# A change to a kernel

A Trainium2 kernel in Tile. Each change is traced through the code before it is run; then its result is given, and at the end why.

## The inputs

The reference program's inputs, by name, type and shape:

~~~text
L0_attn_x: float32 [4, 1024, 256]
L0_attn_w_qkv: float32 [768, 256]
L0_attn_w_proj: float32 [256, 256]
L0_attn_b_proj: float32 [256]
L0_attn_q_gamma: float32 [16]
L0_attn_q_beta: float32 [16]
L0_attn_k_gamma: float32 [16]
L0_attn_k_beta: float32 [16]
L0_ffn_w_gate: int32 [768, 256]
L0_ffn_w_up: int32 [768, 256]
L0_ffn_w_down: int32 [256, 768]
L1_attn_w_qkv: float32 [256, 768]
L1_attn_w_out: float32 [256, 256]
L1_attn_head_scales: float32 [8]
L1_ffn_norm_weight: float32 [256]
L1_ffn_router_weight: float32 [16, 256]
L1_ffn_router_bias: float32 [16]
L1_ffn_fc1_weight: float32 [12, 1024, 256]
L1_ffn_fc1_bias: float32 [12, 1024]
L1_ffn_fc2_weight: float32 [12, 256, 1024]
L1_ffn_fc2_bias: float32 [12, 256]
L1_ffn_constant_vectors: float32 [2, 256]
~~~

## The kernel

This version passes the check below. Parts that the changes do not touch are left out, as marked.

~~~python
from contextlib import ExitStack
import numpy as np
import concourse.bass as bass
import concourse.tile as tile
from concourse import mybir
from concourse._compat import with_exitstack
from concourse.masks import make_identity
F32 = mybir.dt.float32
BF16 = mybir.dt.bfloat16
I32 = mybir.dt.int32
AF = mybir.ActivationFunctionType
ALU = mybir.AluOpType
AX = mybir.AxisListType
PSUM = bass.MemoryType.PSUM
DRAM = bass.MemoryType.DRAM
P = 128
B, S, C = 4, 1024, 256
N = B * S
NT = N // P
TB = S // P
H0, D0, G0 = 16, 16, 4
H1, D1, G1 = 8, 32, 2
FF0 = 768
# ... lines 24 to 26 left out
NCOL = NSLOT // P
# ... lines 28 to 30 left out
def postln_layers_kernel(ctx: ExitStack, tc: tile.TileContext, a: dict, out: bass.AP):
    nc = tc.nc
    const = ctx.enter_context(tc.tile_pool(name="const", bufs=1))
    dram = ctx.enter_context(tc.tile_pool(name="dram", bufs=1, space=DRAM))
# ... lines 35 to 41 left out
    neg_half = const.tile([P, 1], F32, name="neg_half")
    nc.gpsimd.memset(neg_half, -0.5)
# ... lines 44 to 49 left out
    x_d = dram.tile([N, C], F32, name="x_d")
    xn_d = dram.tile([N, C], F32, name="xn_d")
    x_rows = x_d.rearrange("(p t) d -> p t d", t=NT)
    xn_rows = xn_d.rearrange("(p t) d -> p t d", t=NT)
    lg = const.tile([P, NT, E], F32, name="lg")
    def transpose_to(dst, src, pool, name):
        n = dst.shape[1]
        pt = pool.tile([P, 512], F32, tag="m", name=name)
        for i in range(n):
            nc.tensor.transpose(pt[:, i * P : (i + 1) * P], src(i), ident)
        nc.any.tensor_copy(dst, pt[:, : n * P].rearrange("p (n q) -> p n q", n=n))
    def inv_std(work, var, n, name):
        rs = work.tile([P, n], F32, tag="rstd", bufs=4, name=f"rs_{name}")
        nc.gpsimd.tensor_scalar(rs, var, 1e-5, None, ALU.add)
        nc.gpsimd.tensor_tensor(rs, rs, neg_half.to_broadcast([P, n]), ALU.pow)
        return rs
    def normalise(x, mean, rs):
        nc.vector.tensor_scalar(x, x, mean, rs, ALU.subtract, ALU.mult)
    with ExitStack() as main:
        ps_big = main.enter_context(tc.tile_pool(name="ps_big", bufs=3, space=PSUM))
        ps_av = main.enter_context(tc.tile_pool(name="ps_av", bufs=1, space=PSUM))
# ... lines 71 to 77 stand in the diff
            return ps_m.tile([P, 512], F32, tag="m", name=name)
        def load_xin(b, j, name):
            t = act.tile([P, 2, 256], F32, tag="xin", bufs=2, name=f"xin{name}_{b}_{j}")
            lo = b * S + j * 256
            nc.sync.dma_start(t, a["xT"][:, lo : lo + 256].rearrange("(c p) n -> p c n", p=P))
            return t
        w0 = wp.tile([P, 2, 3 * C], F32, name="w0")
        for c in range(2):
            nc.sync.dma_start(w0[:, c], a["w0qkv"][c * P : (c + 1) * P, :])
        cosT = act.tile([P, TB, D0], F32, tag="tmp", bufs=2, name="cosT")
        nc.scalar.dma_start(cosT, a["cos"].rearrange("(t p) d -> p t d", p=P))
        sinT = act.tile([P, TB, D0], F32, tag="tmp", bufs=2, name="sinT")
        nc.scalar.dma_start(sinT, a["sin"].rearrange("(t p) d -> p t d", p=P))
        gam = act.tile([P, 2, D0], F32, tag="avs", bufs=2, name="gam")
        nc.scalar.dma_start(gam.rearrange("p s d -> p (s d)"), a["gamma"].partition_broadcast(P))
        bet = act.tile([P, 2, D0], F32, tag="avs", bufs=2, name="bet")
        nc.scalar.dma_start(bet.rearrange("p s d -> p (s d)"), a["beta"].partition_broadcast(P))
        wsum0 = act.tile([P, 32], F32, tag="hT", bufs=1, name="wsum0")
        for c in range(2):
            w3 = w0[:, c, 0 : 2 * C].rearrange("p (h d) -> p h d", h=32)
            nc.vector.tensor_reduce(wsum0, w3, AX.X, ALU.add)
            nc.vector.tensor_scalar_mul(wsum0, wsum0, -1.0 / D0)
            nc.vector.tensor_tensor(w3, w3, wsum0.unsqueeze(2).to_broadcast([P, 32, D0]), ALU.add)
        half = D0 // 2
        swaps = ((slice(0, half), slice(half, D0)), (slice(half, D0), slice(0, half)))
        gc, gs, bt = [], [], []
        for s in range(2):
            k = float(D0) ** -0.5 if s == 0 else 1.0
            c_, s_, b_ = [wp.tile([P, TB, D0], F32, name=f"rope_{n}_{s}") for n in ("gc", "gs", "bt")]
            x_ = act.tile([P, TB, D0], F32, tag="tmpz", bufs=1, name=f"rope_x_{s}")
            for dst, vec, m in ((c_, gam, k * D0**0.5), (b_, bet, k)):
                nc.vector.tensor_tensor(dst, cosT, vec[:, s : s + 1, :].to_broadcast([P, TB, D0]), ALU.mult)
                nc.vector.tensor_scalar_mul(dst, dst, m)
            for dst, vec, m in ((s_, gam, k * D0**0.5), (x_, bet, k)):
                for to, of in swaps:
                    nc.vector.tensor_tensor(
                        dst[:, :, to], sinT[:, :, to], vec[:, s : s + 1, of].to_broadcast([P, TB, half]), ALU.mult
                    )
                nc.vector.tensor_scalar_mul(dst, dst, m)
            nc.vector.tensor_tensor(b_, b_, x_, ALU.add)
            gc.append(c_)
            gs.append(s_)
            bt.append(b_)
        tokq = []
        for i in range(2):
            tok = act.tile([P, TB, 4, 32], F32, name=f"tokq_{i}")
            nc.gpsimd.memset(tok, 0.0)
            tokq.append(tok)
        tokk = act.tile([P, TB, 4, 32], F32, name="tokk")
        nc.vector.memset(tokk, 0.0)
        nc.vector.memset(tokk[:, :, :, 16:17], 1.0)
        va0 = act.tile([P, TB, H0, 32], F32, name="va0")
# ... lines 130 to 133 left out
        def project_qk(b, pr, first=False):
            def piece(j, big):
                if j == 0:
                    heads[b, pr] = (
                        act.tile([P, TB, 2, 8, D0], F32, tag="xr", bufs=1, name=f"xr_{b}_{pr}"),
                        act.tile([P, TB, 2, 8], F32, tag="ss", bufs=1, name=f"ss_{b}_{pr}"),
                    )
                xr, ss = heads[b, pr]
                xin = load_xin(b, j, f"k{pr}")
                ps = bank(f"qk0_{b}_{pr}_{j}", big)
                for i in range(2):
                    for c in range(2):
                        nc.tensor.matmul(
                            ps[:, i * 256 : (i + 1) * 256],
                            xin[:, c, i * P : (i + 1) * P],
                            w0[:, c, pr * 256 : (pr + 1) * 256],
                            start=c == 0,
                            stop=c == 1,
# ... lines 152 to 174 stand in the diff
                xin = load_xin(b, j, "v")
                ps = bank(f"v0_{b}_{j}", big)
                for i in range(2):
                    for c in range(2):
                        nc.tensor.matmul(
                            ps[:, i * 256 : (i + 1) * 256],
                            xin[:, c, i * P : (i + 1) * P],
                            w0[:, c, 512:768],
                            start=c == 0,
                            stop=c == 1,
                        )
                nc.scalar.copy(va0[:, 2 * j : 2 * j + 2, :, 0:D0], ps.rearrange("p (t h d) -> p t h d", t=2, h=H0))
            return [lambda big, j=j: piece(j, big) for j in range(4)]
        class Maxima:
            def __init__(self, b, g, engines):
# ... lines 190 to 214 stand in the diff
                for i in range(4):
                    nc.tensor.transpose(
                        pt[:, i * P : (i + 1) * P], src[:, 4 * u + i].rearrange("p h d -> p (h d)"), ident
                    )
                nc.scalar.copy((self.kT if s else self.qT)[:, u * 512 : (u + 1) * 512], pt)
            def pair(self, i, hp):
                t, u = i // 2, i % 2
                sc = ps_big.tile([P, 2, 512], F32, tag="big", name=f"mx0_{self.b}_{self.g}_{t}_{u}_{hp}")
                for j in range(2):
                    r = slice(64 * hp + 32 * j, 64 * hp + 32 * j + 32)
# ... lines 225 to 227 left out
                        self.kT[r, u * 512 : (u + 1) * 512],
                        start=True,
                        stop=True,
                    )
# ... lines 232 to 243 stand in the diff
            def pair(self, i, hp):
                qb, kt = i // 8, i % 8
                sc = ps_big.tile([P, 2, 512], F32, tag="big", name=f"sc0_{self.b}_{self.g}_{i}_{hp}")
                for j in range(2):
                    r = slice(64 * hp + 32 * j, 64 * hp + 32 * j + 32)
# ... lines 249 to 260 left out
            def values(self, i):
# ... lines 262 to 264 left out
                for h in range(4):
                    nc.tensor.matmul(
# ... lines 267 to 270 left out
                        stop=kt == TB - 1,
                    )
                if kt == TB - 1:
                    self.avs[qb] = act.tile([P, 512], F32, tag="avs", bufs=2, name=f"avs0_{self.b}_{self.g}_{qb}")
                    nc.scalar.copy(self.avs[qb], self.av)
            def unload(self, qb, big=False):
                pt = bank(f"pto_{self.b}_{self.g}_{qb}", big)
                for t in range(4):
                    nc.tensor.transpose(pt[:, t * P : (t + 1) * P], self.avs[qb][:, t * P : (t + 1) * P], ident)
                p4 = pt.rearrange("p (t h d) -> p t h d", t=4, h=4)
                rc = act.tile([P, 4, 4], F32, tag="rc", bufs=2, name=f"rc_{self.b}_{self.g}_{qb}")
                nc.vector.reciprocal(rc, p4[:, :, :, D0])
                nc.vector.tensor_tensor(
                    self.oq[:, 4 * qb : 4 * qb + 4, 64 * self.g : 64 * self.g + 64].rearrange(
                        "p t (h d) -> p t h d", h=4
                    ),
                    p4[:, :, :, 0:D0],
                    rc.unsqueeze(3).to_broadcast([P, 4, 4, D0]),
                    ALU.mult,
                )
        xs = {}
        def load_x(b):
# ... lines 293 to 301 stand in the diff
            x, mv = xs[b, t], mvs[b]
            nc.vector.tensor_tensor(x, ps, x, ALU.add)
            st = act.tile([P, 6], F32, tag="bnst", bufs=4, name=f"st_{name}_{b}_{t}")
# ... lines 305 to 313 stand in the diff
                if c == 0:
                    oTs[h] = act.tile([P, 2, 512], F32, tag="hT", bufs=1, name=f"oT{name}_{b}_{h}")
                pt = bank(f"pt{name}_{b}_{h}_{c}", big)
                for i in range(4):
                    nc.tensor.transpose(
                        pt[:, i * P : (i + 1) * P], oqs[b][:, 4 * h + i, c * P : (c + 1) * P], ident
                    )
                nc.scalar.copy(oTs[h][:, c, :], pt)
            def project(j, big):
                ps = bank(f"pp{name}_{b}_{j}", big)
                for i in range(2):
                    q = slice((2 * j + i) % 4 * P, ((2 * j + i) % 4 + 1) * P)
# ... lines 326 to 330 left out
                    add_residual(b, 2 * j + i, ps[:, i * 256 : (i + 1) * 256], name)
            out = []
            for h in range(2):
                out += [lambda big, h=h, c=c: turn(h, c, big) for c in range(2)]
# ... lines 335 to 340 stand in the diff
                for i in range(2):
                    o = (2 * c + i) * P
                    nc.tensor.transpose(pt[:, o : o + P], xs[b, 2 * j + i][:, c * P : (c + 1) * P], ident)
            nc.scalar.copy(d.rearrange("p c n -> p (c n)"), pt)
            return d
        def ffn0(b):
            xT, hT = {}, {}
            def turn(j, big):
                xT[j] = turn_x(b, j, "f", big)
            def gate_up(j, f, big):
                if f == 0:
                    hT[j] = act.tile([P, FF0 // P, 256], F32, tag="hT", bufs=1, name=f"hT_{b}_{j}")
                ps = bank(f"gu_{b}_{j}_{f}", big)
                for i, w in enumerate((wg, wu)):
                    for c in range(2):
                        nc.tensor.matmul(
                            ps[:, i * 256 : (i + 1) * 256],
                            w[:, c, f * P : (f + 1) * P],
                            xT[j][:, c, :],
                            start=c == 0,
                            stop=c == 1,
                        )
                sg = act.tile([P, 256], F32, tag="sg", bufs=1, name=f"sg_{b}_{j}_{f}")
                nc.scalar.activation(sg, ps[:, 0:256], AF.Tanh, scale=0.5)
                nc.vector.scalar_tensor_tensor(sg, sg, 1.0, ps[:, 0:256], ALU.add, ALU.mult)
                nc.vector.tensor_tensor(hT[j][:, f, :], ps[:, 256:512], sg, ALU.mult)
            def down(j, i, big):
                dn = bank(f"dn_{b}_{j}_{i}", big)
                for f in range(FF0 // P):
                    nc.tensor.matmul(
                        dn[:, :C],
                        hT[j][:, f, i * P : (i + 1) * P],
                        wd[:, f, :],
                        start=f == 0,
                        stop=f == FF0 // P - 1,
                    )
                add_residual(b, 2 * j + i, dn[:, :C], "f")
            out = [lambda big: turn(0, big)]
            for j in range(4):
                out += [lambda big, j=j, f=f: gate_up(j, f, big) for f in range(FF0 // P)]
                if j < 3:
                    out.append(lambda big, j=j: turn(j + 1, big))
# ... lines 383 to 389 stand in the diff
                for i in range(2):
                    st = act.tile([P, 6], F32, tag="bnst", bufs=4, name=f"st_r_{b}_{j}_{i}")
                    nc.vector.bn_stats(st, xs[b, 2 * j + i])
# ... lines 393 to 418 stand in the diff
                        )
                nc.vector.tensor_tensor(
                    lg[:, t0 : t0 + 2, :],
                    pl[:, : 2 * E].rearrange("p (t e) -> p t e", t=2),
# ... lines 423 to 429 stand in the diff
            def turn(j, big):
                if j == 0:
                    for g in range(G1):
                        qTs[b, g] = act.tile([P, S], F32, tag="q1", bufs=G1, name=f"qT1_{b}_{g}")
                        kTs[b, g] = act.tile([P, S], F32, tag="k1", bufs=G1, name=f"kT1_{b}_{g}")
                    va1[b] = act.tile([P, TB, C], F32, tag="va1", bufs=1, name=f"va1_{b}")
                xT[j] = turn_x(b, j, "a", big)
            def piece(j, s, big):
                ps = bank(f"p1_{b}_{j}_{s}", big)
                for i in range(2):
                    for c in range(2):
                        if s == 2:
                            lhs, rhs = xT[j][:, c, i * P : (i + 1) * P], w1v[:, c, :]
                        else:
                            lhs, rhs = (w1qf, w1k)[s][:, c, i * P : (i + 1) * P], xT[j][:, c, :]
                        nc.tensor.matmul(ps[:, i * 256 : (i + 1) * 256], lhs, rhs, start=c == 0, stop=c == 1)
                if s == 2:
                    nc.scalar.copy(va1[b][:, 2 * j : 2 * j + 2, :].rearrange("p t c -> p (t c)"), ps)
                else:
                    for g in range(G1):
                        to = (qTs, kTs)[s][b, g][:, j * 256 : (j + 1) * 256]
                        nc.scalar.copy(to, ps[:, g * 256 : (g + 1) * 256])
            out = []
            for j in range(4):
                out.append(lambda big, j=j: turn(j, big))
                out += [lambda big, j=j, s=s: piece(j, s, big) for s in range(3)]
            return out
        mx_units = [(t, u) for t in range(TB) for u in range(1 + t // 4)]
        sc_units = [(qb, kt) for qb in range(2) for kt in range(4 * qb + 4)]
        class Maxima1:
            def __init__(self, b, g):
                self.b, self.g = b, g
                self.part = act.tile([P, TB, 2, 4], F32, tag="part", bufs=3, name=f"part1_{b}_{g}")
                self.nmT = act.tile([P, S], BF16, tag="nmT", bufs=2, name=f"nmT_{b}_{g}")
            def unit(self, i):
# ... lines 465 to 469 left out
                    ps_big.tile([P, 2, 512], F32, tag="big", name=f"mx1_{self.b}_{self.g}_{t}_{u}_{hp}")
                    for hp in range(2)
                ]
                for h in range(4):
                    r = slice(32 * h, 32 * h + 32)
# ... lines 475 to 484 left out
                for hp in range(2):
                    nc.vector.tensor_reduce(
                        self.part[:, t, u, 2 * hp : 2 * hp + 2], scs[hp][:, :, :n], AX.X, ALU.max, negate=True
                    )
            def split(self, u):
                ts = slice(4 * u, 4 * u + 4)
                m = self.part[:, ts, 0, :]
# ... lines 492 to 497 left out
            def turn(self, u):
                pt = ps_big.tile([P, 2 * S], BF16, tag="big", name=f"ptm_{self.b}_{self.g}_{u}")
                for i in range(4):
                    nc.tensor.transpose(
                        pt[:, i * P : (i + 1) * P], nm3[:, i].rearrange("p h d -> p (h d)"), ident_h
                    )
                nc.vector.tensor_copy(self.nmT[:, u * 512 : (u + 1) * 512], pt[:, :512])
        class Attend1:
            def __init__(self, m, oq):
                self.m, self.oq, self.b, self.g, self.pes, self.avs = m, oq, m.b, m.g, {}, {}
            def scores(self, i):
# ... lines 509 to 511 left out
                    ps_big.tile([P, 2, 512], F32, tag="big", name=f"sc1_{self.b}_{self.g}_{i}_{hp}")
# ... lines 513 to 527 left out
                for hp in range(2):
# ... lines 529 to 541 left out
                    pes.append(pe)
# ... lines 543 to 566 left out
            def unload(self, qb):
                pt = ps_big.tile([P, 2, 512], F32, tag="big", name=f"pto1_{self.b}_{self.g}_{qb}")
                for k in range(2):
                    for t in range(4):
                        q = slice(t * P, (t + 1) * P)
                        nc.tensor.transpose(pt[:, k, q], self.avs[qb, k][:, q], ident)
                p5 = pt.rearrange("p k (t h d) -> p k t h d", t=4, h=4)
                rc = act.tile([P, 4, 4], F32, tag="rc", bufs=2, name=f"rc1_{self.b}_{self.g}_{qb}")
                nc.vector.reciprocal(rc, p5[:, 1, :, :, 0])
                nc.vector.tensor_tensor(
                    self.oq[:, 4 * qb : 4 * qb + 4, P * self.g : P * self.g + P].rearrange(
                        "p t (h d) -> p t h d", h=4
                    ),
                    p5[:, 0],
                    rc.unsqueeze(3).to_broadcast([P, 4, 4, D1]),
                    ALU.mult,
                )
        groups = {}
        oq0, oq1, ends = {}, {}, {}
        both_pool = (nc.gpsimd, nc.gpsimd)
        def first_units(b):
            oq0[b] = act.tile([P, TB, C], F32, tag="oq", bufs=2, name=f"oq0_{b}")
            last = None
            for g in range(G0):
                n = 4 * b + g
                at = Attend(groups[n], oq0[b])
                mx = groups.get(n + 1)
                for i in range(16):
                    for hp in range(2):
                        exp = at.pair(i, hp)
                        red = mx.pair(i, 1 - hp) if mx is not None else None
                        exp()
                        if red is not None:
                            red()
                        if hp == 0:
                            if i > 0:
# ... lines 603 to 622 stand in the diff
            def end(big):
                last.unload(1, big)
            ends[b] = end
        def second_units(b):
            oq1[b] = act.tile([P, TB, C], F32, tag="oq", bufs=2, name=f"oq1_{b}")
            now = Maxima1(b, 0)
            for i in range(12):
# ... lines 630 to 632 left out
                if i == 5:
                    now.turn(0)
                if i == 11:
                    now.split(1)
                yield
            last = None
            for g in range(G1):
                nxt = Maxima1(b, g + 1) if g + 1 < G1 else None
                at = Attend1(now, oq1[b])
                for i in range(12):
                    at.scores(i)
                    if i > 0:
                        at.values(i - 1)
                    elif last is not None:
                        last.values(11)
                    if i == 1:
                        now.turn(1)
                        if last is not None:
                            last.unload(1)
                    if nxt is not None:
# ... lines 653 to 655 left out
                        if i == 5:
                            nxt.turn(0)
                        if i == 11:
                            nxt.split(1)
                    if i == 6:
                        at.unload(0)
                    yield
                last, now = at, nxt
            last.values(11)
            last.unload(1)
        def weave(units, n, pieces, big, mid=(), at=0):
# ... lines 667 to 672 stand in the diff
                    continue
                left = len(pieces)
                while left and (done < total * (u + 1) // n):
                    pieces.pop(0)(big)
# ... lines 677 to 687 stand in the diff
        b0p = wp.tile([P, C], F32, name="b0p")
        nc.scalar.dma_start(b0p, a["b0p"].partition_broadcast(P))
        w0p = wp.tile([P, 2, C], F32, name="w0p")
# ... lines 691 to 703 stand in the diff
        w1k = wp.tile([P, 2, C], F32, name="w1k")
        nc.scalar.dma_start(w1k, a["w1k"].rearrange("(c p) f -> p c f", p=P))
        w1v = wp.tile([P, 2, C], F32, name="w1v")
        nc.scalar.dma_start(w1v, a["w1v"].rearrange("(c p) f -> p c f", p=P))
        w1o = wp.tile([P, 2, C], F32, name="w1o")
        nc.scalar.dma_start(w1o, a["w1o"].rearrange("(c p) f -> p c f", p=P))
        dirs = wp.tile([P, H1, 3], F32, name="dirs")
        nc.scalar.dma_start(dirs.rearrange("p h d -> p (h d)"), a["dirs"].partition_broadcast(P))
# ... lines 712 to 721 stand in the diff
            nc.vector.tensor_scalar_mul(w1q[:, c], w1q[:, c], float(D1) ** -0.5)
            nc.vector.tensor_tensor(w1q[:, c, :, 0:3], w1q[:, c, :, 0:3], wdir, ALU.add)
        wr = wp.tile([P, 2, E], F32, name="wr")
        nc.scalar.dma_start(wr, a["wr"].rearrange("(c p) e -> p c e", p=P))
        rb = wp.tile([P, E], F32, name="rb")
# ... lines 727 to 757 stand in the diff
                second_units(b - 1), 36, first_end(b) + project_qk(b + 1, 1) + project_v(b + 1) + ffn[:cut], True
            )
            weave(
                first_units(b + 1),
                64,
# ... lines 763 to 774 stand in the diff
    mw = ctx.enter_context(tc.tile_pool(name="mw", bufs=1))
    mo = ctx.enter_context(tc.tile_pool(name="mo", bufs=1))
    def load_expert(e):
        f1 = mw.tile([P, 2, FF1], F32, tag="f1", bufs=2, name=f"f1_{e}")
        nc.sync.dma_start(f1, a["fc1"][e].rearrange("(c p) f -> p c f", p=P))
        f2 = mw.tile([P, FF1 // P, C], F32, tag="f2", bufs=2, name=f"f2_{e}")
        nc.scalar.dma_start(f2, a["fc2"][e].rearrange("(c p) f -> p c f", p=P))
        return f1, f2
    cv = mw.tile([P, 2, C], F32, name="cv")
# ... lines 784 to 786 left out
    b2 = mw.tile([P, EM, C], F32, name="b2")
    nc.sync.dma_start(b2.rearrange("p e c -> p (e c)"), a["b2"].partition_broadcast(P))
    loaded = [load_expert(0)]
    before = mw.tile([P, P], F32, name="before")
# ... lines 791 to 796 left out
    eidx_i = mw.tile([P, E], I32, name="eidx_i")
# ... lines 798 to 800 left out
    tok_i = mw.tile([P, NT], I32, name="tok_i")
    nc.gpsimd.iota(tok_i, pattern=[[1, NT]], base=0, channel_multiplier=NT)
    trash_i = mw.tile([P, 1], I32, name="trash_i")
# ... lines 804 to 809 left out
    zeros = mw.tile([P, C], F32, name="zeros")
    nc.gpsimd.memset(zeros, 0.0)
    zeros_i = mw.tile([P, NCOL + 1], I32, name="zeros_i")
    nc.gpsimd.memset(zeros_i, 0)
    tabs = []
    for j in range(NTAB):
        tb = dram.tile([NSLOT + P, 1], I32, name=f"tab_{j}")
        nc.sync.dma_start(tb.rearrange("(p f) o -> p (f o)", p=P), zeros_i)
        tabs.append(tb)
    eo_d = dram.tile([NSLOT + P, C], F32, name="eo_d")
    nc.sync.dma_start(eo_d[NSLOT : NSLOT + P, :], zeros)
    xall = mo.tile([P, NT, C], F32, name="xall")
    xn = mo.tile([P, NT, C], F32, name="xn")
    for t in range(0, NT, 8):
        nc.sync.dma_start(xn[:, t : t + 8, :], xn_rows[:, t : t + 8, :])
        nc.sync.dma_start(xall[:, t : t + 8, :], x_rows[:, t : t + 8, :])
    xs = [xall[:, t] for t in range(NT)]
    def over_e(v):
        return v.unsqueeze(2).to_broadcast([P, NT, E])
    eidx_b = eidx.unsqueeze(1).to_broadcast([P, NT, E])
    red = mo.tile([P, NT], F32, name="red")
    nc.vector.tensor_reduce(red, lg, AX.X, ALU.max)
    nc.vector.tensor_tensor(lg, lg, over_e(red), ALU.subtract)
    nc.scalar.activation(lg, lg, AF.Exp)
    nc.vector.tensor_reduce(red, lg, AX.X, ALU.add)
    nc.vector.reciprocal(red, red)
    nc.vector.tensor_tensor(lg, lg, over_e(red), ALU.mult)
# ... lines 837 to 874 left out
    wk, slots = [], []
# ... lines 876 to 913 left out
    src = mo.tile([P, NCOL], I32, name="src")
    with nc.allow_low_precision(reason="sums of one row number and zeros, below 2^24"):
        nc.vector.tensor_reduce(src, tabv.rearrange("p j c -> p c j"), AX.X, ALU.add)
    gs = mo.tile([P, NT], F32, name="gs")
# ... lines 918 to 938 left out
    for e in range(EM):
# ... lines 940 to 952 left out
        hT = mo.tile([P, FF1 // P, CAP], F32, tag="hTm", bufs=2, name=f"hTm_{e}")
        for f in range(0, FF1 // P, 2):
            ph = ps_big.tile([P, S], F32, tag="big", name=f"ph_{e}_{f}")
# ... lines 956 to 982 left out
    GRP = 8
    for t0 in range(0, NT, GRP):
        mv = mo.tile([P, GRP, 2], F32, tag="mvo", bufs=2, name=f"mvo_{t0}")
        for t in range(t0, t0 + GRP):
# ... lines 987 to 996 left out
            st = mo.tile([P, 6], F32, tag="bnst", bufs=4, name=f"st_o_{t}")
            nc.vector.bn_stats(st, xs[t])
            nc.vector.bn_aggr(mv[:, t - t0], st)
        rs = inv_std(mo, mv[:, :, 1], GRP, f"o_{t0}")
# ... lines 1001 to 1003 left out
def _arrays(i):
# ... lines 1005 to 1010 left out
    dirs = np.array([[(h >> 2 & 1) * 2 - 1, (h >> 1 & 1) * 2 - 1, (h & 1) * 2 - 1] for h in range(H1)], f)
    dirs = (dirs / np.sqrt(f(3.0))).astype(f)
# ... lines 1013 to 1058 left out
~~~

## The check

Each version is built for the chip and then run in the instruction-level simulator with its race detector on. The run must end, and the outputs must be finite and agree with the reference within bounds. A version can fail by a data race, a semaphore race, a deadlock, NaN or inf, wrong values, a read of memory that it has not written, or a refusal by the build. The simulator fills memory that was never written with NaN and refuses most reads of bytes that still belong to an earlier tile. Tile gives a tile its slot at its first write; tiles of one tag take their slots in the order in which the code first writes them, while other ready work may be reordered; a deadlock over slots is found when the kernel is built.

## Change 1, to the kernel above

~~~diff
--- before.py
+++ after.py
@@ -71,7 +71,20 @@
         ps_m = main.enter_context(tc.tile_pool(name="ps_m", bufs=1, space=PSUM))
         wp = main.enter_context(tc.tile_pool(name="wp", bufs=1))
         act = main.enter_context(tc.tile_pool(name="act", bufs=1))
-        main.enter_context(tc.manual_schedule(engines={mybir.EngineType.PE}))
+        main.enter_context(tc.manual_schedule())
+        due = []
+        now_at = [0]
+        def later(n, fn):
+            due.append((now_at[0] + n, fn))
+        def tick():
+            now_at[0] += 1
+            run = [f for at, f in due if at <= now_at[0]]
+            due[:] = [d for d in due if d[0] > now_at[0]]
+            for f in run:
+                f()
+        def flush():
+            while due:
+                tick()
         def bank(name, big):
             if big:
                 return ps_big.tile([P, 2, 512], F32, tag="big", name=name)[:, 0, :]
@@ -152,23 +165,32 @@
                         )
                 x = xr[:, 2 * j : 2 * j + 2].rearrange("p t s h d -> p (t s h d)")
                 nc.scalar.copy(x, ps)
-                sq = act.tile([P, 512], F32, tag="sq", bufs=1, name=f"sq0_{b}_{pr}_{j}")
-                nc.gpsimd.tensor_tensor(sq, x, x, ALU.mult)
-                nc.vector.tensor_reduce(
-                    ss[:, 2 * j : 2 * j + 2].rearrange("p t s h -> p (t s h)"),
-                    sq.rearrange("p (h d) -> p h d", d=D0),
-                    AX.X,
-                    ALU.add,
-                )
-                if j == 3:
-                    flat = ss.rearrange("p t s h -> p (t s h)")
-                    if first:
+                part = ss[:, 2 * j : 2 * j + 2].rearrange("p t s h -> p (t s h)")
+                def squares():
+                    sq = act.tile([P, 512], F32, tag="sq", bufs=1, name=f"sq0_{b}_{pr}_{j}")
+                    nc.gpsimd.tensor_tensor(sq, x, x, ALU.mult)
+                    def sums():
+                        nc.vector.tensor_reduce(part, sq.rearrange("p (h d) -> p h d", d=D0), AX.X, ALU.add)
+                    return sums
+                def roots(k):
+                    p = part[:, 16 * k : 16 * k + 16]
+                    if k == 0:
+                        nc.gpsimd.tensor_scalar(part, part, D0 * 1e-6, None, ALU.add)
+                    nc.gpsimd.tensor_tensor(p, p, neg_half.to_broadcast([P, 16]), ALU.pow)
+                if first:
+                    squares()()
+                    if j == 3:
+                        flat = ss.rearrange("p t s h -> p (t s h)")
                         nc.vector.tensor_scalar_add(flat, flat, D0 * 1e-6)
                         nc.scalar.activation(flat, flat, AF.Sqrt)
                         nc.vector.reciprocal(flat, flat)
-                    else:
-                        nc.gpsimd.tensor_scalar(flat, flat, D0 * 1e-6, None, ALU.add)
-                        nc.gpsimd.tensor_tensor(flat, flat, neg_half.to_broadcast([P, TB * 16]), ALU.pow)
+                else:
+                    def start():
+                        sums = squares()
+                        later(1, sums)
+                    later(1, start)
+                    for k in range(2):
+                        later(3 + k, lambda k=k: roots(k))
             return [lambda big, j=j: piece(j, big) for j in range(4)]
         def project_v(b):
             def piece(j, big):
@@ -190,25 +212,39 @@
                 self.b, self.g, self.tok = b, g, tokq[g % 2]
                 xr, ss = heads[b, g // 2]
                 hs = slice(4 * (g % 2), 4 * (g % 2) + 4)
-                engines[0].memset(self.tok[:, :, :, 16:17], 0.0)
-                for s, u in ((0, 0), (0, 1), (1, 0), (1, 1)):
+                def over_heads(v, ts):
+                    return v[:, ts, :].unsqueeze(2).to_broadcast([P, 4, 4, v.shape[-1]])
+                def rotate(s, u):
                     eng, to_tok = engines[s], (self.tok, tokk)[s]
                     ts = slice(4 * u, 4 * u + 4)
                     x = xr[:, ts, s, hs, :]
                     y = act.tile([P, 4, 4, D0], F32, tag="tmp", bufs=2, name=f"y0_{b}_{g}_{s}_{u}")
                     z = act.tile([P, 4, 4, D0], F32, tag="tmpz", bufs=1, name=f"z0_{b}_{g}_{s}_{u}")
-                    def over_heads(v):
-                        return v[:, ts, :].unsqueeze(2).to_broadcast([P, 4, 4, v.shape[-1]])
+                    if (s, u) == (0, 0):
+                        eng.memset(self.tok[:, :, :, 16:17], 0.0)
                     for to, of in swaps:
-                        eng.tensor_tensor(z[:, :, :, to], x[:, :, :, of], over_heads(gs[s][:, :, to]), ALU.mult)
-                    eng.tensor_tensor(y, x, over_heads(gc[s]), ALU.mult)
+                        eng.tensor_tensor(z[:, :, :, to], x[:, :, :, of], over_heads(gs[s][:, :, to], ts), ALU.mult)
+                        yield
+                    eng.tensor_tensor(y, x, over_heads(gc[s], ts), ALU.mult)
+                    yield
                     eng.tensor_tensor(y, y, z, ALU.add)
-                    r = ss[:, ts, s, hs].unsqueeze(3).to_broadcast([P, 4, 4, D0])
-                    eng.tensor_tensor(y, y, r, ALU.mult)
-                    eng.tensor_tensor(to_tok[:, ts, :, 0:D0], y, over_heads(bt[s]), ALU.add)
+                    yield
+                    eng.tensor_tensor(y, y, ss[:, ts, s, hs].unsqueeze(3).to_broadcast([P, 4, 4, D0]), ALU.mult)
+                    yield
+                    eng.tensor_tensor(to_tok[:, ts, :, 0:D0], y, over_heads(bt[s], ts), ALU.add)
+                    yield
+                def steps():
+                    for s, u in ((0, 0), (1, 0), (0, 1), (1, 1)):
+                        yield from rotate(s, u)
+                self.left = steps()
                 self.part = act.tile([P, TB, 2, 4], F32, tag="part", bufs=3, name=f"part0_{b}_{g}")
                 self.qT = act.tile([P, S], F32, tag="qT", bufs=3, name=f"qT0_{b}_{g}")
                 self.kT = act.tile([P, S], F32, tag="kT", bufs=3, name=f"kT0_{b}_{g}")
+            def rotate(self, n=None):
+                while n is None or n > 0:
+                    if next(self.left, self) is self:
+                        return
+                    n = n if n is None else n - 1
             def turn(self, s, u, big=False, name=""):
                 pt = bank(f"pt{s}_{self.b}_{self.g}_{u}{name}", big)
                 src = tokk if s else self.tok
@@ -232,12 +268,11 @@
                 return lambda: nc.vector.tensor_reduce(
                     self.part[:, t, u, 2 * hp : 2 * hp + 2], sc, AX.X, ALU.max, negate=True
                 )
-            def close(self, u, big=False):
+            def close(self, u):
                 ts = slice(4 * u, 4 * u + 4)
                 nc.vector.tensor_tensor(
                     self.tok[:, ts, :, 16], self.part[:, ts, 0, :], self.part[:, ts, 1, :], ALU.min
                 )
-                self.turn(0, u, big, "a")
         class Attend:
             def __init__(self, m, oq):
                 self.m, self.oq, self.b, self.g, self.pes, self.avs = m, oq, m.b, m.g, {}, {}
@@ -293,9 +328,9 @@
             for t in range(TB):
                 x = act.tile([P, C], F32, tag="x", bufs=2 * TB, name=f"x_{b}_{t}")
                 nc.sync.dma_start(x, a["x"][(b * TB + t) * P : (b * TB + t + 1) * P, :])
-                nc.gpsimd.tensor_tensor(x, x, b0p, ALU.add)
                 xs[b, t] = x
-        mvs = {}
+                later(4 + t, lambda x=x: nc.gpsimd.tensor_tensor(x, x, b0p, ALU.add))
+        mvs, open_rows = {}, set()
         def add_residual(b, t, ps, name):
             if t % 2 == 0:
                 mvs[b] = act.tile([P, 2, 2], F32, tag="mv", bufs=4, name=f"mv_{name}_{b}_{t}")
@@ -305,9 +340,16 @@
             nc.vector.bn_stats(st, x)
             nc.vector.bn_aggr(mv[:, t % 2], st)
             if t % 2:
-                rs = inv_std(act, mv[:, :, 1], 2, f"{name}_{b}_{t}")
-                for i in range(2):
-                    normalise(xs[b, t - 1 + i], mv[:, i, 0:1], rs[:, i : i + 1])
+                key = (b, t // 2)
+                def root():
+                    rs = inv_std(act, mv[:, :, 1], 2, f"{name}_{b}_{t}")
+                    def rows():
+                        for i in range(2):
+                            normalise(xs[b, t - 1 + i], mv[:, i, 0:1], rs[:, i : i + 1])
+                        open_rows.discard(key)
+                    later(1, rows)
+                open_rows.add(key)
+                later(1, root)
         def out_project(b, oqs, w, name):
             oTs = {}
             def turn(h, c, big):
@@ -335,6 +377,7 @@
                 out += [lambda big, j=j: project(j, big) for j in (2 * h, 2 * h + 1)]
             return out
         def turn_x(b, j, name, big):
+            assert (b, j) not in open_rows
             d = act.tile([P, 2, 256], F32, tag="xT", bufs=2, name=f"xT{name}_{b}_{j}")
             pt = bank(f"ptx{name}_{b}_{j}", big)
             for c in range(2):
@@ -383,7 +426,9 @@
                 out += [lambda big, j=j, i=i: down(j, i, big) for i in range(2)]
             return out
         def route(b):
-            def piece(j, big):
+            xns, xnT = {}, {}
+            def stats(j, big):
+                assert (b, j) not in open_rows
                 t0 = b * TB + 2 * j
                 ms = act.tile([P, 2], F32, tag="ms", bufs=2, name=f"ms_{b}_{j}")
                 mv = act.tile([P, 2, 2], F32, tag="mv", bufs=4, name=f"mvr_{b}_{j}")
@@ -393,26 +438,35 @@
                     nc.vector.bn_aggr(mv[:, i], st)
                 nc.vector.tensor_tensor(ms, mv[:, :, 0], mv[:, :, 0], ALU.mult)
                 nc.vector.tensor_tensor(ms, ms, mv[:, :, 1], ALU.add)
-                rr = inv_std(act, ms, 2, f"rms_{b}_{j}")
-                xn = act.tile([P, 2, C], F32, tag="xn", bufs=1, name=f"xn_{b}_{j}")
-                for i in range(2):
-                    x = xs[b, 2 * j + i]
-                    nc.vector.scalar_tensor_tensor(xn[:, i], x, rr[:, i : i + 1], nw, ALU.mult, ALU.mult)
-                    nc.sync.dma_start(x_rows[:, t0 + i, :], x)
-                nc.sync.dma_start(xn_rows[:, t0 : t0 + 2, :], xn)
-                d = act.tile([P, 2, 256], F32, tag="xT", bufs=2, name=f"xnT_{b}_{j}")
+                def root():
+                    rr = inv_std(act, ms, 2, f"rms_{b}_{j}")
+                    def rows():
+                        xn = act.tile([P, 2, C], F32, tag="xn", bufs=1, name=f"xn_{b}_{j}")
+                        xns[j] = xn
+                        for i in range(2):
+                            x = xs[b, 2 * j + i]
+                            nc.vector.scalar_tensor_tensor(xn[:, i], x, rr[:, i : i + 1], nw, ALU.mult, ALU.mult)
+                            nc.sync.dma_start(x_rows[:, t0 + i, :], x)
+                        nc.sync.dma_start(xn_rows[:, t0 : t0 + 2, :], xn)
+                    later(1, rows)
+                later(1, root)
+            def turn(j, big):
+                xn = xns[j]
+                xnT[j] = d = act.tile([P, 2, 256], F32, tag="xT", bufs=2, name=f"xnT_{b}_{j}")
                 pt = bank(f"ptn_{b}_{j}", big)
                 for c in range(2):
                     for i in range(2):
                         o = (2 * c + i) * P
                         nc.tensor.transpose(pt[:, o : o + P], xn[:, i, c * P : (c + 1) * P], ident)
                 nc.scalar.copy(d.rearrange("p c n -> p (c n)"), pt)
+            def logits(j, big):
+                t0 = b * TB + 2 * j
                 pl = bank(f"pl_{b}_{j}", big)
                 for i in range(2):
                     for c in range(2):
                         nc.tensor.matmul(
                             pl[:, i * E : (i + 1) * E],
-                            d[:, c, i * P : (i + 1) * P],
+                            xnT[j][:, c, i * P : (i + 1) * P],
                             wr[:, c, :],
                             start=c == 0,
                             stop=c == 1,
@@ -423,7 +477,15 @@
                     rb.unsqueeze(1).to_broadcast([P, 2, E]),
                     ALU.add,
                 )
-            return [lambda big, j=j: piece(j, big) for j in range(4)]
+            st, tu, lo = [
+                [lambda big, j=j, f=f: f(j, big) for j in range(4)] for f in (stats, turn, logits)
+            ]
+            out = [st[0], wait, wait, tu[0]]
+            for j in range(1, 4):
+                out += [st[j], lo[j - 1], wait, tu[j]]
+            return out + [lo[3]]
+        def wait(big):
+            pass
         qTs, kTs, va1 = {}, {}, {}
         def project1(b):
             xT = {}
@@ -603,20 +665,25 @@
                                 at.values(i - 1)
                             elif last is not None:
                                 last.values(15)
-                    if i == 2:
+                            if i == 3:
+                                groups[n].turn(0, 1, name="a")
+                            if i == 5 and last is not None:
+                                last.unload(1)
+                            if i == 10 and mx is not None:
+                                mx.turn(0, 0, name="a")
+                            if i == 11:
+                                at.unload(0)
+                            if i >= 12 and n + 2 in groups:
+                                groups[n + 2].turn((i - 12) // 2, i % 2)
+                    if i == 0:
                         groups[n].close(1)
-                    if i == 3 and last is not None:
-                        last.unload(1)
-                    if i == (8 if g == 2 else 2):
-                        if n + 2 < G0 * B:
-                            nb, ng = divmod(n + 2, G0)
-                            groups[n + 2] = Maxima(nb, ng, both_pool)
-                    if i == 9 and mx is not None:
+                    if i == 3 and n + 2 < G0 * B:
+                        nb, ng = divmod(n + 2, G0)
+                        groups[n + 2] = Maxima(nb, ng, both_pool)
+                    if i >= 4 and n + 2 in groups:
+                        groups[n + 2].rotate(4)
+                    if i == 8 and mx is not None:
                         mx.close(0)
-                    if i == 10:
-                        at.unload(0)
-                    if i >= 12 and n + 2 in groups:
-                        groups[n + 2].turn((i - 12) // 2, i % 2)
                     yield
                 last = at
             last.values(15)
@@ -667,6 +734,7 @@
             mid = list(mid)
             done, total = 0, len(pieces) + len(mid)
             for u, _ in enumerate(units):
+                tick()
                 if u >= at and mid:
                     mid.pop(0)(big)
                     done += 1
@@ -677,11 +745,14 @@
                     done, left = done + 1, left - 1
             for piece in pieces:
                 piece(big)
+                tick()
         def straight(pieces):
             for k, piece in enumerate(pieces):
                 piece(k % 3 != 0)
+                tick()
         straight(project_qk(0, 0, first=True))
         groups[0] = Maxima(0, 0, (nc.gpsimd, nc.vector))
+        groups[0].rotate()
         for k in range(4):
             groups[0].turn(k // 2, k % 2, big=k % 2 == 0)
         groups[1] = Maxima(0, 1, both_pool)
@@ -691,13 +762,17 @@
         nc.scalar.dma_start(w0p, a["w0p"].rearrange("(c p) f -> p c f", p=P))
         def dequant(src, name, n, scale):
             w = wp.tile([P, n, 2 * FF0 // n], F32, name=name)
-            for u in range(2):
-                cs = slice(u * n // 2, (u + 1) * n // 2)
-                wi = act.tile([P, n // 2, 2 * FF0 // n], I32, tag="pe", bufs=4, name=f"{name}_i{u}")
-                nc.scalar.dma_start(wi, a[src].rearrange("(c p) f -> p c f", p=P)[:, cs, :])
-                nc.gpsimd.tensor_copy(w[:, cs, :], wi)
-            nc.vector.tensor_scalar_mul(w, w, scale)
-            return w
+            parts = []
+            def load():
+                wi = act.tile([P, n, 2 * FF0 // n], I32, tag="hT", bufs=1, name=f"{name}_i")
+                nc.sync.dma_start(wi, a[src].rearrange("(c p) f -> p c f", p=P))
+                parts.append(wi.rearrange("p c f -> p (c f)"))
+            def convert(k):
+                cs = slice(k * FF0 // 2, (k + 1) * FF0 // 2)
+                wf = w.rearrange("p c f -> p (c f)")[:, cs]
+                nc.gpsimd.tensor_copy(wf, parts[0][:, cs])
+                later(1, lambda: nc.vector.tensor_scalar_mul(wf, wf, scale))
+            return w, [load, None] + [lambda k=k: convert(k) for k in range(4)]
         w1q = wp.tile([P, 2, H1, D1], F32, name="w1q")
         nc.scalar.dma_start(w1q.rearrange("p c h d -> p c (h d)"), a["w1q"].rearrange("(c p) f -> p c f", p=P))
         w1qf = w1q.rearrange("p c h d -> p c (h d)")
@@ -712,10 +787,11 @@
         hsc = wp.tile([P, H1], F32, name="hsc")
         nc.scalar.dma_start(hsc, a["hs"].partition_broadcast(P))
         dhs = wp.tile([P, H1, 3], F32, name="dhs")
-        nc.vector.tensor_tensor(dhs, dirs, hsc.unsqueeze(2).to_broadcast([P, H1, 3]), ALU.mult)
         wdir = wp.tile([P, H1, 3], F32, name="wdir")
         wsum = wp.tile([P, H1], F32, name="wsum")
-        for c in range(2):
+        def geometric(c):
+            if c == 0:
+                nc.vector.tensor_tensor(dhs, dirs, hsc.unsqueeze(2).to_broadcast([P, H1, 3]), ALU.mult)
             nc.vector.tensor_tensor(wdir, w1q[:, c, :, 0:3], dirs, ALU.mult)
             nc.vector.tensor_reduce(wsum, wdir, AX.X, ALU.add)
             nc.vector.tensor_tensor(wdir, dhs, wsum.unsqueeze(2).to_broadcast([P, H1, 3]), ALU.mult)
@@ -727,31 +803,38 @@
         nc.scalar.dma_start(rb, a["rb"].partition_broadcast(P))
         nw = wp.tile([P, C], F32, name="nw")
         nc.scalar.dma_start(nw, a["nw"].partition_broadcast(P))
-        load_x(0)
-        early = project_v(0) + project_qk(0, 1, first=True)
+        early = project_v(0) + project_qk(0, 1)
         for i in range(16):
             for red in [groups[0].pair(i, hp) for hp in range(2)]:
                 red()
+            tick()
+            groups[1].rotate(5)
             if i == 8:
                 groups[0].close(0)
-            if 3 <= i < 7:
-                groups[1].turn((i - 3) // 2, (i - 3) % 2)
-            if 7 <= i < 15 and i != 8:
+            if i == 10:
+                groups[0].turn(0, 0, name="a")
+            elif 12 <= i:
+                groups[1].turn((i - 12) // 2, i % 2)
+            elif early and i != 4:
                 early.pop(0)(False)
-        for piece in early:
-            piece(False)
-        wg = dequant("wg", "wg", 2, 1.0 / 127.0)
-        wu = dequant("wu", "wu", 2, 0.5 / 127.0)
-        wd = dequant("wd", "wd", 6, 1.0 / 127.0)
+        assert not early
+        prep = [lambda: load_x(0), None, lambda: geometric(0), lambda: geometric(1)]
+        wg, steps = dequant("wg", "wg", 2, 1.0 / 127.0)
+        prep += steps
+        wu, steps = dequant("wu", "wu", 2, 0.5 / 127.0)
+        prep += steps
+        wd, steps = dequant("wd", "wd", 6, 1.0 / 127.0)
+        prep += steps
+        prep = [(lambda big, f=f: f()) if f else wait for f in prep]
         def first_end(b):
             return [lambda big: ends[b](big)] + out_project(b, oq0, w0p, "a0")
         def second_end(b):
             return out_project(b, oq1, w1o, "a1") + route(b)
         cut = 19
-        weave(first_units(0), 64, [], False, project_qk(1, 0), 26)
+        weave(first_units(0), 64, prep, False, project_qk(1, 0), 30)
         straight(project_qk(1, 1) + project_v(1))
         load_x(1)
-        weave(first_units(1), 64, first_end(0) + ffn0(0) + project1(0), False, project_qk(2, 0), 26)
+        weave(first_units(1), 64, first_end(0) + ffn0(0) + project1(0), False, project_qk(2, 0), 30)
         for b in (1, 2):
             ffn = ffn0(b)
             weave(
@@ -763,12 +846,13 @@
                 second_end(b - 1) + [lambda big, b=b: load_x(b + 1)] + ffn[cut:] + project1(b),
                 False,
                 project_qk(b + 2, 0) if b + 2 < B else (),
-                26,
+                30,
             )
         weave(second_units(2), 36, first_end(3) + ffn0(3), True)
         straight(project1(3))
         weave(second_units(3), 36, second_end(2), True)
         straight(second_end(3))
+        flush()
     ps_big = ctx.enter_context(tc.tile_pool(name="ps_ph", bufs=2, space=PSUM))
     ps_av = ctx.enter_context(tc.tile_pool(name="ps_py", bufs=2, space=PSUM))
     ps_m = ctx.enter_context(tc.tile_pool(name="ps_pt", bufs=2, space=PSUM))
~~~

### Trace

1. Hunks in order.
   - (a) `manual_schedule()` covers all engines. `later`, `tick`, `flush` and the list `due` are new.
   - (b) `project_qk`: sq, sums and roots are deferred (tags sq, ss, each bufs=1).
   - (c) `Maxima`: the rotation becomes a generator (tags tmp, tmpz; tok, tokk).
   - (d) `close` no longer turns.
   - (e) `load_x` defers the b0p add (tag x, bufs=16).
   - (f) `add_residual` defers root and rows (mv, rstd) and keeps `open_rows`; `turn_x` gains an assert.
   - (g) `route` is split into stats, turn and logits with `wait` pieces (ms, mv, xn bufs=1, xT bufs=2).
   - (h) `first_units` has new places for turn, close, unload and rotate.
   - (i) `weave` and `straight` tick.
   - (j) `dequant` works in pieces through tag hT; `geometric(c)` is a function.
   - (k) The prologue loop, `prep`, start 30 instead of 26, and a final `flush()`.

2. `tick` builds `run`, trims `due`, then calls. A callback that calls `later(1, ...)` appends for the next tick, so nothing is lost. Loop variables: `lambda k=k`, `lambda x=x` and `j=j, f=f` are bound, and `key`, `mv`, `part`, `x` are locals of one call. No late binding appears.

3. Does emission order hold for sq, bufs=1? Piece j runs after tick n. Tick n+1 runs `start`, which writes sq_j and appends sums_j for n+2. Piece j+1 then appends its start for n+2. At n+2 the list order is sums_j, start_{j+1}, so the reader of the old sq comes before the new write. This needs at most one qk piece per tick.
   - `straight` ticks after each piece.
   - The mid branch pops one and hits `continue`.
   - The second weave has 9+4+4+19 = 36 pieces over 36 units.
   - The prologue pops one per i.
   All hold.

4. Roots: `part` is 2*2*8 = 32 columns. `roots(0)` adds the epsilon to all 32 and powers 0:16; `roots(1)` powers 16:32. They fall at +3 and +4, after sums at +2. Each element gets one add and one power. `neg_half` is written at the top.

5. Does a rotation read ss too early? Mid pieces run at u=30..33, so the last roots fall at ticks 36 and 37. `Maxima` for the next batch is created at g=2, i=3, u=35, when `heads[b+1,0]` exists. Rotation steps: six per call, 24 in all, four per i from i=4 to 9. The first ss multiply is step 5, at u=37, on ts 0:4 (pieces 0 and 1, whose last root is at tick 35). The first ss multiply on ts 4:8 is step 17, i=8, u=40, after tick 37. In order.

6. xr and ss, bufs=1. xr_{b+1,0} is first written at u=30; the last rotation from xr_{b,1} is g=1, i=9, u=25. In the prologue `groups[1].rotate(5)` ends its 24 steps at i=4. `early` pops at i=0,1,2,3,5,6,7,8, so the first four are v pieces and xr_0_1 is first written at i=5. Eight pops empty the list and `assert not early` holds. The last roots fall at ticks of i=11 and 12, long before `groups[2]` rotates.

7. tok and tokk. `groups[n+2]` shares tok with group n. `close(1)` is at i=0 and `turn(0, 1, name="a")` at i=3 under hp==0; the memset and first rotation steps come at i=4. tokk was last read by the turns at i=14 and 15 of the previous group. New turns run at i=12..15, after the rotation ends at i=9. Column 16 is zeroed in the first step of (0,0), before any turn of that group.

8. Is the max folded in before attention needs it? qb=1 starts at i=8 and its half of qT is turned at i=3. For the next group, maxima pairs for t=0..3 end at i=7, `close(0)` follows i=8, and `turn(0, 0, name="a")` at i=10 overwrites qT[:, 0:512], which pairs of t>=4 no longer read. `close(1)` at i=0 follows the last reduction of the previous group. qT with bufs=3 holds n, n+1, n+2; group n-1 has no later reader.

9. avs: `last.values(15)` at i=0 makes the tile, `last.unload(1)` at i=5 reads it, and values(7) at i=8 writes the next. `at.unload(0)` at i=11 reads it. Two slots suffice. The last group's unload is piece 0 of the next weave.

10. Route: stats at T, root T+1, rows T+2, turn T+3, because two pieces stand between stats(j) and turn(j) and no weave holding `route` exceeds one per tick (25+1+17+16+4 = 63 over 64; 25 over 36). So `xns[j]` exists. xn_{j+1} is written after turn(j). xT_2 of the FFN survives the cut at 19 in one xT slot, so one slot is left for xnT; `lo[j-1]` precedes `tu[j]`, so that single slot is free at each turn. This was the likeliest slot deadlock, and the ordering of `out` closes it.

11. Asserts. The weave of `first_end(3) + ffn0(3)` has 45 pieces over 36 units, sometimes two per tick. turn(0) is index 9 and key (3,0) opened at index 3; turn(1) is index 16. Rows close after two ticks. For `first_units(1)` the count is 9+36+16+4 = 65 over 64; only u=63 takes two, both of project1. `stats(0)` follows project(3), whose key is (b,3), and reads key (b,0). No assert fires.

12. mv, bufs=4, and rstd, bufs=4: at most about two pairs are open, so no first write waits on a later reader. x: `load_x(2)` follows lo[3] of route(0), after all x_0 rows and stores were emitted. The b0p adds at 4..11 ticks come before any residual on that batch.

13. `dequant`: wi has 1536 fp32-sized columns, 6144 bytes, the same as the 6*256 hT tile. Each load follows the previous matrix's fourth convert, which is emitted in its own piece. Converts cover 4*384 = 1536. The scale follows one tick later on the same slice. 22 prep pieces plus 4 mid finish within 64 units, before `ffn0(0)`. `geometric(0)` writes dhs before its use; `project1(0)` comes later.

14. Engines: Pool takes only SBUF operands (sq, ss, tok, x, int copy). PSUM readers remain DVE and ACT, as the Trainium skill page on PSUM demands. The closures deferred by `later` read no PSUM; the maxima reduction does, and it is called in the same step. `flush()` runs before the pools close, so the x_rows stores are recorded before the later loads.

15. Weighing. Every deferred reader is emitted before the reuse of its slot, and no read precedes its writer. The riskiest new access is the ss multiply at u=37, closed by start 30 and the roots at 33..37. What remains is all-engine order across left-out lines such as the second layer's values. The forecast is a pass.

Verdict before the run: it passes the check (chance of passing: 82 in 100).

### Result

The version passed the check. It also gave the right result on a Trainium2 chip.

## Why change 1 passed

A near version deadlocked:

~~~text
DeadlockException: Deadlock detected!
Tile xr_0_1_395 (needed by I-404, InstTensorCopy from kernel.py::167) is waiting for a slot of tag 'xr' of pool 'act' (bufs=1); all of that tag's slots are held by xr_0_0_157.
Tile xink1_0_3_459 (needed by I-460, InstDMACopy from kernel.py::95) is waiting for a slot of tag 'xin' of pool 'act' (bufs=2); all of that tag's slots are held by xink1_0_1_419, xink1_0_2_438.
Tile qk0_0_1_1_421 (needed by I-422, InstMatmult from kernel.py::159) is waiting for a slot of tag 'm' of pool 'ps_m' (bufs=1); all of that tag's slots are held by qk0_0_1_0_399.
[cut]
~~~

From that version to this one:

~~~diff
--- before.py
+++ after.py
@@ -809,5 +809,5 @@
                 red()
             tick()
-            groups[1].rotate(4)
+            groups[1].rotate(5)
             if i == 8:
                 groups[0].close(0)
@@ -816,5 +816,5 @@
             elif 12 <= i:
                 groups[1].turn((i - 12) // 2, i % 2)
-            elif early:
+            elif early and i != 4:
                 early.pop(0)(False)
         assert not early
~~~

The place where the near version broke is the prologue, where `xr` has one slot. `groups[1].rotate(...)` still reads `xr_0_0`, while the fifth `early` piece first writes `xr_0_1` by `nc.scalar.copy(x, ps)`.

The rotation has 24 steps, and the last read of `xr_0_0` is step 21, `eng.tensor_tensor(y, x, over_heads(gc[s], ts), ALU.mult)`. With `rotate(5)`, 20 steps are emitted by i=3 and the last 4 at i=4. `early and i != 4` puts the new copy at i=5.

In the near version `rotate(4)` had emitted 20 steps after i=4, and `elif early` issued the copy in that same trip. Step 21 came at i=5, after that trip's `tick()` had emitted the Pool multiply of `squares()` on the new `x`. The copy waits for step 21 to free the slot, the multiply waits for the copy, and step 21 stands behind the multiply. The message names the copy (I-404) and the holder `xr_0_0_157`; the Pool link is likely, read from the code. The `xin` and `m` waits likely queue behind it.

The deciding rule is the slot rule of the check with the order in the code, which `manual_schedule()` here fixes on every engine. The old kernel emitted the whole rotation in the `Maxima` constructor, before any `early` piece. `rotate(5)` alone, with a piece at i=4, would also put step 21 first (not run).

The trace in hindsight. Step 6 decided it: "`groups[1].rotate(5)` ends its 24 steps at i=4" and "xr_0_1 is first written at i=5" both recount correctly, with pops at i=0,1,2,3,5,6,7,8. It did not note that step 21 is the last reader, nor the Pool multiply that would close the cycle.

Step 15 ranks the `ss` multiply at u=37 as riskiest and step 10 calls the `xT` slot in `route` the likeliest slot deadlock, while the near version broke at the `xr` place of step 6. Step 12's "at most about two pairs" is an estimate. Step 14 does not cover `exp()`, whose body is left out. The pass settles the slot order for the build; the reported chip run gave the right result.

To carry over. When `manual_schedule()` fixes the order on the engines and a block is split into steps interleaved with work that first writes the next tile of a one-slot tag, count the step that last reads the old tile and check that it is emitted before that write and before anything on its own engine that needs the new tile.
